# Loading and pacing of the last unit's key and value tiles in a two-layer cross-attention kernel

A Trainium2 kernel in Tile, reviewed for correctness before it was run.

## The reference

~~~python
import numpy as np
import jax
import jax.numpy as jnp
def _softmax(x, axis=-1):
    return jax.nn.softmax(x, axis=axis)
def _gelu(x):
    return jax.nn.gelu(x, approximate=True)
def _silu(x):
    return jax.nn.silu(x)
def _sigmoid(x):
    return jax.nn.sigmoid(x)
def _layernorm(x, axis=-1, eps=1e-05):
    m = jnp.mean(x, axis=axis, keepdims=True)
    v = jnp.var(x, axis=axis, keepdims=True)
    return (x - m) / jnp.sqrt(v + eps)
def _scatter_add(tgt, idx, src, axis=0):
    return tgt.at[idx].add(src)
def _segment_sum(src, seg, n):
    return jax.ops.segment_sum(src, seg, n)
kernel_name = 'mk_xattn_seq_d2_seqx_r2_f949a3'
def setup_inputs(seed: int=0):
    np.random.seed(seed)
    _w = jnp.asarray
    def _rec_inputs():
        import jax
        import jax.numpy as jnp
        _rk = jax.random.key(seed)
        x = -0.0001108 + 0.9999 * jax.random.normal(jax.random.fold_in(_rk, 1), (8, 100, 640), jnp.float32)
        _lenS = 100 - jax.random.randint(jax.random.fold_in(_rk, 7), (8,), 0, max(1, 100 // 4) + 1, jnp.int32)
        _lenS2 = 722 - jax.random.randint(jax.random.fold_in(_rk, 8), (8,), 0, max(1, 722 // 4) + 1, jnp.int32)
        _ctx_2048P = jax.random.normal(jax.random.fold_in(_rk, 11), (8, 16, 1024), jnp.float32)
        _ctx_2048c = jax.random.dirichlet(jax.random.fold_in(_rk, 511), 0.3 * jnp.ones((16,), jnp.float32), (8, 722))
        _ctx_2048t = jnp.einsum('bsk,bkd->bsd', _ctx_2048c, _ctx_2048P)
        _ctx_2048t = _ctx_2048t * jax.lax.rsqrt(jnp.mean(jnp.square(_ctx_2048t)) + 1e-12) * 0.953939
        ctx_2048 = -0.000395056 + 1.00006 * (_ctx_2048t + 0.3 * jax.random.normal(jax.random.fold_in(_rk, 611), (8, 722, 1024), jnp.float32))
        fside_S_0 = jax.random.uniform(jax.random.fold_in(_rk, 12), (100,), jnp.float32, 0.0, 0.999707)
        return (x, ctx_2048, fside_S_0)
    x, ctx_2048, fside_S_0 = _rec_inputs()
    def _L0_xattn_setup():
        import jax, jax.numpy as jnp
        import numpy as np
        NUM_HEADS = 20
        TEXT_LEN = 77
        IP_SCALE = 1.0
        def _attend(q, k, v, sm_scale):
            scores = jnp.einsum('bhsd,bhld->bhsl', q, k) * sm_scale
            probs = jax.nn.softmax(scores, axis=-1)
            return jnp.einsum('bhsl,bhld->bhsd', probs, v)
        def _split_heads(x, h):
            b, s, c = x.shape
            return x.reshape(b, s, h, c // h).transpose(0, 2, 1, 3)
        def _merge_heads(x):
            b, h, s, d = x.shape
            return x.transpose(0, 2, 1, 3).reshape(b, s, h * d)
        key = jax.random.key(seed)
        ks = jax.random.split(key, 8)
        B, S, C, CC, L = (8, 2048, 640, 1024, TEXT_LEN + 4)
        sd_q = 1.0 / np.sqrt(C)
        sd_kv = 1.0 / np.sqrt(CC)
        return {'hidden_states': jax.random.normal(ks[0], (B, S, C), jnp.float32), 'encoder_hidden_states': jax.random.normal(ks[1], (B, L, CC), jnp.float32), 'Wq': jax.random.normal(ks[2], (C, C), jnp.float32) * sd_q, 'Wk': jax.random.normal(ks[3], (C, CC), jnp.float32) * sd_kv, 'Wv': jax.random.normal(ks[4], (C, CC), jnp.float32) * sd_kv, 'Wk_ip': jax.random.normal(ks[5], (C, CC), jnp.float32) * sd_kv, 'Wv_ip': jax.random.normal(ks[6], (C, CC), jnp.float32) * sd_kv, 'Wo': jax.random.normal(ks[7], (C, C), jnp.float32) * sd_q, 'bo': jnp.zeros((C,), jnp.float32)}
    _L0_xattn_all = _L0_xattn_setup()
    _L0_xattn_in = {k: v for k, v in _L0_xattn_all.items() if k in ('Wq', 'Wk', 'Wv', 'Wk_ip', 'Wv_ip', 'Wo', 'bo')}
    del _L0_xattn_all
    def _L1_xattn_setup():
        import jax, jax.numpy as jnp
        import numpy as np
        import math
        HEADS = 20
        NUM_TOKENS = 4
        SEM_SCALE = 0.5
        IP_SCALE = 1.0
        TEXT_LEN = 77
        def _split_heads(x, B, H, D):
            return x.reshape(B, -1, H, D).transpose(0, 2, 1, 3)
        key = jax.random.key(seed)
        ks = jax.random.split(key, 10)
        B, S, C, CD = (4, 2048, 640, 1024)
        def g(k, shape, std=1.0):
            return jax.random.normal(k, shape, dtype=jnp.float32) * std
        return {'hidden_states': g(ks[0], (B, S, C)), 'encoder_hidden_states': g(ks[1], (B, TEXT_LEN + NUM_TOKENS, CD)), 'spatial_mask': jax.random.uniform(ks[2], (S,), dtype=jnp.float32), 'Wq': g(ks[3], (C, C), 1.0 / math.sqrt(C)), 'Wk': g(ks[4], (CD, C), 1.0 / math.sqrt(CD)), 'Wv': g(ks[5], (CD, C), 1.0 / math.sqrt(CD)), 'Wk_ip': g(ks[6], (CD, C), 1.0 / math.sqrt(CD)), 'Wv_ip': g(ks[7], (CD, C), 1.0 / math.sqrt(CD)), 'Wout': g(ks[8], (C, C), 1.0 / math.sqrt(C)), 'bout': jnp.zeros((C,), dtype=jnp.float32)}
    _L1_xattn_all = _L1_xattn_setup()
    _L1_xattn_in = {k: v for k, v in _L1_xattn_all.items() if k in ('Wq', 'Wk', 'Wv', 'Wk_ip', 'Wv_ip', 'Wout', 'bout')}
    del _L1_xattn_all
    return {'x': x, 'ctx_2048': ctx_2048, 'fside_S_0': fside_S_0, 'L0_xattn_Wq': _L0_xattn_in['Wq'], 'L0_xattn_Wk': _L0_xattn_in['Wk'], 'L0_xattn_Wv': _L0_xattn_in['Wv'], 'L0_xattn_Wk_ip': _L0_xattn_in['Wk_ip'], 'L0_xattn_Wv_ip': _L0_xattn_in['Wv_ip'], 'L0_xattn_Wo': _L0_xattn_in['Wo'], 'L0_xattn_bo': _L0_xattn_in['bo'], 'L1_xattn_Wq': _L1_xattn_in['Wq'], 'L1_xattn_Wk': _L1_xattn_in['Wk'], 'L1_xattn_Wv': _L1_xattn_in['Wv'], 'L1_xattn_Wk_ip': _L1_xattn_in['Wk_ip'], 'L1_xattn_Wv_ip': _L1_xattn_in['Wv_ip'], 'L1_xattn_Wout': _L1_xattn_in['Wout'], 'L1_xattn_bout': _L1_xattn_in['bout']}
def reference(x, ctx_2048, fside_S_0, L0_xattn_Wq, L0_xattn_Wk, L0_xattn_Wv, L0_xattn_Wk_ip, L0_xattn_Wv_ip, L0_xattn_Wo, L0_xattn_bo, L1_xattn_Wq, L1_xattn_Wk, L1_xattn_Wv, L1_xattn_Wk_ip, L1_xattn_Wv_ip, L1_xattn_Wout, L1_xattn_bout):
    import jax
    import jax.numpy as jnp
    def _L0_xattn_ref(hidden_states, encoder_hidden_states, Wq, Wk, Wv, Wk_ip, Wv_ip, Wo, bo):
        import jax, jax.numpy as jnp
        import numpy as np
        NUM_HEADS = 20
        TEXT_LEN = 77
        IP_SCALE = 1.0
        def _attend(q, k, v, sm_scale):
            scores = jnp.einsum('bhsd,bhld->bhsl', q, k) * sm_scale
            probs = jax.nn.softmax(scores, axis=-1)
            return jnp.einsum('bhsl,bhld->bhsd', probs, v)
        def _split_heads(x, h):
            b, s, c = x.shape
            return x.reshape(b, s, h, c // h).transpose(0, 2, 1, 3)
        def _merge_heads(x):
            b, h, s, d = x.shape
            return x.transpose(0, 2, 1, 3).reshape(b, s, h * d)
        residual = hidden_states
        B, S, C = hidden_states.shape
        H = NUM_HEADS
        D = C // H
        sm_scale = 1.0 / jnp.sqrt(jnp.asarray(D, hidden_states.dtype))
        text = encoder_hidden_states[:, :TEXT_LEN, :]
        ip = encoder_hidden_states[:, TEXT_LEN:, :]
        q = _split_heads(hidden_states @ Wq.T, H)
        k = _split_heads(text @ Wk.T, H)
        v = _split_heads(text @ Wv.T, H)
        out_text = _merge_heads(_attend(q, k, v, sm_scale))
        k_ip = _split_heads(ip @ Wk_ip.T, H)
        v_ip = _split_heads(ip @ Wv_ip.T, H)
        out_ip = _merge_heads(_attend(q, k_ip, v_ip, sm_scale))
        out = out_text + IP_SCALE * out_ip
        out = out @ Wo.T + bo
        return out + residual
    def _L1_xattn_ref(hidden_states, encoder_hidden_states, spatial_mask, Wq, Wk, Wv, Wk_ip, Wv_ip, Wout, bout):
        import jax, jax.numpy as jnp
        import numpy as np
        import math
        HEADS = 20
        NUM_TOKENS = 4
        SEM_SCALE = 0.5
        IP_SCALE = 1.0
        TEXT_LEN = 77
        def _split_heads(x, B, H, D):
            return x.reshape(B, -1, H, D).transpose(0, 2, 1, 3)
        B, S, C = hidden_states.shape
        D = C // HEADS
        scale = 1.0 / math.sqrt(D)
        residual = hidden_states
        text = encoder_hidden_states[:, :TEXT_LEN]
        ip = encoder_hidden_states[:, TEXT_LEN:]
        q = hidden_states @ Wq
        k_text = text @ Wk
        v_text = text @ Wv
        q_h = _split_heads(q, B, HEADS, D)
        k_h = _split_heads(k_text, B, HEADS, D)
        v_h = _split_heads(v_text, B, HEADS, D)
        logits = jnp.einsum('bhqd,bhkd->bhqk', q_h, k_h) * scale
        probs = jax.nn.softmax(logits, axis=-1)
        text_out = jnp.einsum('bhqk,bhkd->bhqd', probs, v_h)
        text_out = text_out.transpose(0, 2, 1, 3).reshape(B, S, C)
        ip_k = ip @ Wk_ip
        ip_v = ip @ Wv_ip
        ip_k_h = _split_heads(ip_k, B, HEADS, D)
        ip_v_h = _split_heads(ip_v, B, HEADS, D)
        scores = jnp.einsum('bhqd,bhkd->bhqk', q_h, ip_k_h) * scale
        text_probs = jax.nn.softmax(jnp.einsum('bqc,bkc->bqk', q, k_text) * scale, axis=-1)
        q_sem = jnp.einsum('bqk,bkc->bqc', text_probs, text)
        sem = jnp.einsum('bqc,bnc->bqn', q_sem, ip) * scale
        sem = jax.lax.stop_gradient(sem)
        fused = scores + SEM_SCALE * sem[:, None, :, :]
        ip_probs = jax.nn.softmax(fused, axis=-1)
        ip_probs = ip_probs * spatial_mask[None, None, :, None]
        ip_out = jnp.einsum('bhqk,bhkd->bhqd', ip_probs, ip_v_h)
        ip_out = ip_out.transpose(0, 2, 1, 3).reshape(B, S, C)
        hs = text_out + IP_SCALE * ip_out
        out = hs @ Wout + bout
        out = out + residual
        return out
    x = _L0_xattn_ref(x, ctx_2048, L0_xattn_Wq, L0_xattn_Wk, L0_xattn_Wv, L0_xattn_Wk_ip, L0_xattn_Wv_ip, L0_xattn_Wo, L0_xattn_bo)
    x = _L1_xattn_ref(x, ctx_2048, fside_S_0, L1_xattn_Wq, L1_xattn_Wk, L1_xattn_Wv, L1_xattn_Wk_ip, L1_xattn_Wv_ip, L1_xattn_Wout, L1_xattn_bout)
    return x
_drawn_inputs = setup_inputs
def setup_inputs(seed=0):
    import zlib
    import numpy as np
    out = dict(_drawn_inputs(seed))
    spreads = {'L0_xattn_bo': (0.0, 0.1), 'L1_xattn_bout': (0.0, 0.1)}
    factors = {}
    for name, (base, spread) in spreads.items():
        noise = np.random.default_rng([zlib.crc32(name.encode()), seed]).standard_normal(out[name].shape)
        drawn = base * np.exp(spread * noise) if base else spread * noise
        out[name] = jnp.asarray(drawn.astype(out[name].dtype))
    for name, factor in factors.items():
        out[name] = (out[name] * factor).astype(out[name].dtype)
    return out
~~~

## The kernel before

This version read memory that it had not written, or went out of bounds:

~~~text
RuntimeError: Attempt to read data for sbuf tensor k_15_2_16038 (id: 902) accessed memory that's potentially conflicting with
  - k_15_1_15880 (line 328, id: 896)
~~~

Parts that the change does not touch are left out, as marked.

~~~python
import math
from contextlib import ExitStack
import concourse.bass as bass
import concourse.tile as tile
from concourse import mybir
from concourse.masks import make_identity
from concourse._compat import with_exitstack
F32 = mybir.dt.float32
AF = mybir.ActivationFunctionType
ALU = mybir.AluOpType
AX = mybir.AxisListType
P = 128
B = 8
S = 100
C = 640
CC = 1024
NT = 77
NI = 645
NL = NI - 5 * P
NK = NI + NT
KA = 512
KB = NK - KA
H = 20
D = C // H
NC_ = C // P
NCC = CC // P
NTAIL = NL + NT
SCALE = 1.0 / math.sqrt(D)
SEM_SCALE = 0.5
NU = 2 * B
HC = C // 2
HK = NCC // 2
NB = 5
BLOCKS = [(j * P, (j + 1) * P if j < NB - 1 else NI) for j in range(NB)]
NX = NI - (NB - 1) * P
BIG = [(0, 256), (256, 512), (512, NI)]
PAIRS = [(2 * i, 2 * i + 1) for i in range(NU // 2 - 1)]
GROUPS = [list(p) for p in PAIRS] + [[NU - 2], [NU - 1]]
# ... lines 39 to 56 left out
):
    nc = tc.nc
    PSUM = bass.MemoryType.PSUM
    const = ctx.enter_context(tc.tile_pool(name="const", bufs=1))
    wpool = ctx.enter_context(tc.tile_pool(name="w", bufs=1))
    cpool = ctx.enter_context(tc.tile_pool(name="ctx", bufs=2))
    dram = ctx.enter_context(tc.tile_pool(name="scratch", bufs=1, space=bass.MemoryType.DRAM))
    kt_d = [[dram.tile([P, B * NT], F32, tag=f"kt{l}_{c}", name=f"kt_d{l}_{c}") for c in range(NC_)] for l in range(2)]
    vt_d = [dram.tile([B * NT, C], F32, tag=f"vt{l}", name=f"vt_d{l}") for l in range(2)]
    vl_d = [dram.tile([B * NL, C], F32, tag=f"vl{l}", name=f"vl_d{l}") for l in range(2)]
    x1_d = [dram.tile([P, 2, NC_, S], F32, tag=f"x1_{g}", name=f"x1_d{g}") for g in range(B // 2)]
    q_d = [
        [dram.tile([P, 2, NC_, S], F32, tag=f"q{l}_{g}", name=f"q_d{l}_{g}") for g in range(B // 2)] for l in range(2)
    ]
    k_d = [dram.tile([P, NC_, NI], F32, tag=f"k_{u}", name=f"k_d{u}") for u in range(NU)]
    v_d = [dram.tile([NB * P, C], F32, tag=f"v_{u}", name=f"v_d{u}") for u in range(NU)]
    g_d = [dram.tile([NT, NI], F32, tag=f"g_{b}", name=f"g_d{b}") for b in range(B)]
    ident = const.tile([P, P], F32, tag="ident", name="ident")
    make_identity(nc, ident)
    bias_sb = const.tile([P, 2, NC_], F32, tag="bias", name="bias_sb")
    mask_sb = const.tile([S, 2], F32, tag="mask", name="mask_sb")
    nc.vector.memset(mask_sb[:, 0:1], 1.0)
    W = {}
# ... lines 80 to 84 left out
    def load_quarter(kind, rows, n, i, j):
        t = wpool.tile([P, HK, n], F32, tag=f"w{kind}{i}{j}", name=f"w{kind}{i}{j}")
        nc.sync.dma_start(t, rows[:, HK * i : HK * (i + 1), n * j : n * (j + 1)])
        W[kind, f"b{i + 1}{j + 1}"] = t
    def weight_sums(kind, n, engines):
        b11, b12, b21, b22 = (W[kind, f"b{x}"] for x in ("11", "12", "21", "22"))
        t2, t3, t4 = (wpool.tile([P, HK, n], F32, tag=f"w{kind}t{x}", name=f"w{kind}t{x}") for x in (2, 3, 4))
# ... lines 92 to 99 left out
    def load_wk(src):
        load_quarters("k", src, 2 * P)
        W["k", 4] = wpool.tile([P, NCC, P], F32, tag="wk4", name="wk4")
        nc.sync.dma_start(W["k", 4], src.rearrange("(k p) n -> p k n", p=P)[:, :, 4 * P :])
    def load_x(us, n0, n1):
        t = cpool.tile([P, 2, NCC, NX], F32, tag="x", name=f"x_{us[0]}_{n0}")
# ... lines 106 to 108 left out
    def product_ps(name):
        return pj[0].tile([P, 512], F32, tag="pj", name=name)
# ... lines 111 to 145 left out
    WHICH = {1: "b11", 2: "b21", 3: "b22", 4: "t4", 5: "t1", 6: "t2", 7: "t3"}
# ... lines 147 to 152 left out
    TH = B * NT // 2
    TR = TH - 2 * P
    with ExitStack() as es:
        fp = es.enter_context(tc.tile_pool(name="first", bufs=1))
        pj.append(es.enter_context(tc.tile_pool(name="ps_first", bufs=8, space=PSUM)))
        xt = fp.tile([P, B, NC_, S], F32, tag="x", name="xt")
        wq0 = []
        nc.sync.dma_start(xt[:, :4], x_t[:, :4])
        for k in range(NC_):
            t = fp.tile([P, C], F32, tag="wq", name=f"wq0_{k}", bufs=NC_)
# ... lines 163 to 165 left out
        text = fp.tile([P, NCC, B * NT], F32, tag="text", name="text")
# ... lines 167 to 172 left out
        left_sb = fp.tile([P, NCC, B * NL], F32, tag="left", name="left_sb")
# ... lines 174 to 176 left out
        for c in range(NC_):
            t = fp.tile([P, B * S], F32, tag="q", name=f"q0_{c}", bufs=2)
# ... lines 179 to 193 left out
        st = fp.tile([P, 4, HK, TH], F32, tag="s", name="s_text")
# ... lines 195 to 198 left out
        def text_k(l):
            t = fp.tile([P, 2, 512], F32, tag="ev", name=f"kt4_{l}", bufs=2)
# ... lines 201 to 208 left out
            nc.gpsimd.dma_start(kt_d[l][4].rearrange("p (h n) -> p h n", h=2), t[:, :, :TH])
            for r in range(2):
                t = fp.tile([P, 2, 2, C // 2], F32, tag="evs", name=f"kt_{l}_{r}", bufs=2)
                def product(ps, which, go_on, r=r):
                    for k in range(HK):
                        nc.tensor.matmul(
                            ps[:, :TH], lhsT=W["k", WHICH[which]][:, k, r * P : (r + 1) * P],
                            rhs=sums[which][:, k, :],
                            start=(k == 0 and not go_on), stop=(k == HK - 1), skip_group_check=True,
                        )
                for f in seven(
                    f"pskt_{l}_{r}", product, tuple(t[:, h, m, :TH] for h in range(2) for m in range(2))
                ):
                    f()
                for m in range(2):
                    nc.gpsimd.dma_start(
                        kt_d[l][2 * m + r].rearrange("p (h n) -> p h n", h=2), t[:, :, m, :TH]
                    )
        def text_v(l):
            t = fp.tile([P, 2, 512], F32, tag="ev", name=f"vtr_{l}", bufs=2)
            for m in range(2):
                ps = product_ps(f"psvtr_{l}_{m}")
                for k in range(NCC):
                    for h in range(2):
                        nc.tensor.matmul(
                            ps[64 * h : 64 * h + TR, :HC], lhsT=text[:, k, TH * h + 2 * P : TH * (h + 1)],
                            rhs=W["v", f"b{k // HK + 1}{m + 1}"][:, k % HK],
                            start=(k == 0), stop=(k == NCC - 1),
                        )
                for h in range(2):
                    nc.scalar.copy(t[64 * h : 64 * h + TR, m, :HC], ps[64 * h : 64 * h + TR, :HC])
            for h in range(2):
                nc.gpsimd.dma_start(
                    vt_d[l][h * TH + 2 * P : (h + 1) * TH, :].rearrange("r (m n) -> r m n", m=2),
                    t[64 * h : 64 * h + TR, :, :HC],
                )
        def text_v_blocks(l):
            for r in range(2):
                t = fp.tile([P, 2, 2, HC], F32, tag="evs", name=f"vt_{l}_{r}", bufs=2)
                def product(ps, which, go_on, r=r):
                    for k in range(HK):
                        nc.tensor.matmul(
                            ps[:, :HC], lhsT=sums[which][:, k, r * P : (r + 1) * P], rhs=W["v", WHICH[which]][:, k, :],
                            start=(k == 0 and not go_on), stop=(k == HK - 1), skip_group_check=True,
                        )
                for f in seven(f"psvt_{l}_{r}", product, tuple(t[:, h, m] for h in range(2) for m in range(2))):
                    f()
                for h in range(2):
                    nc.gpsimd.dma_start(
                        vt_d[l][h * TH + r * P : h * TH + (r + 1) * P, :].rearrange("r (m n) -> r m n", m=2), t[:, h]
                    )
        wl = {}
        def load_left(l):
            for k in range(NCC):
                wl[l, k] = fp.tile([P, C], F32, tag="wl", name=f"wl_{l}_{k}", bufs=NCC)
                nc.sync.dma_start(wl[l, k], wvi[l][k * P : (k + 1) * P, :])
        def left_v(l):
            ps = product_ps(f"psvl_{l}")
            for k in range(NCC):
                for m in range(2):
                    nc.tensor.matmul(
                        ps[64 * m : 64 * m + B * NL, :HC], lhsT=left_sb[:, k, :],
                        rhs=wl[l, k][:, m * HC : (m + 1) * HC],
                        start=(k == 0), stop=(k == NCC - 1),
                    )
            t = fp.tile([P, HC], F32, tag="evl", name=f"vl_{l}", bufs=1)
            for m in range(2):
                rows = slice(64 * m, 64 * m + B * NL)
                nc.scalar.copy(t[rows], ps[rows, :HC])
                nc.gpsimd.dma_start(vl_d[l][:, m * HC : (m + 1) * HC], t[rows])
        def sums_of(kind):
            weight_sums(kind, {"v": HC, "k": 2 * P}[kind], (nc.vector, nc.gpsimd))
        with tc.manual_schedule(engines={mybir.EngineType.PE}):
            sums_of("k")
            text_k(0)
            load_wk(wkt[1])
            text_v(0)
            sums_of("v")
            load_left(0)
            text_v_blocks(0)
            load_wv(wvt[1])
            sums_of("k")
            text_k(1)
            load_wk(wki[0])
            left_v(0)
            text_v(1)
            sums_of("v")
            load_left(1)
            text_v_blocks(1)
            load_wv(wvi[0])
            sums_of("k")
            left_v(1)
    ps_sc = ctx.enter_context(tc.tile_pool(name="ps_sc", bufs=1, space=PSUM))
    ps_pt = ctx.enter_context(tc.tile_pool(name="ps_pt", bufs=2, space=PSUM))
    pj[0] = ctx.enter_context(tc.tile_pool(name="ps_pj", bufs=2, space=PSUM))
    spool = ctx.enter_context(tc.tile_pool(name="sums", bufs=1))
    opool = ctx.enter_context(tc.tile_pool(name="made", bufs=2))
    kpool = ctx.enter_context(tc.tile_pool(name="k", bufs=2))
    vpool = ctx.enter_context(tc.tile_pool(name="v", bufs=2))
    tpool = ctx.enter_context(tc.tile_pool(name="tail", bufs=2))
    ppool = ctx.enter_context(tc.tile_pool(name="p", bufs=2))
    stat = ctx.enter_context(tc.tile_pool(name="stat", bufs=3))
    one = ctx.enter_context(tc.tile_pool(name="one", bufs=1))
    ks, vs, qs_, vts, sems, texts, kt5 = {}, {}, {}, {}, {}, {}, {}
    group_of = {u: (g, us.index(u)) for g, us in enumerate(GROUPS) for u in us}
    hsg, resg = {}, {}
    def load_q(u):
        l, b = divmod(u, B)
        t = tpool.tile([P, NC_, S], F32, tag="q", name=f"q_{u}")
        nc.sync.dma_start(t, q_d[l][b // 2][:, b % 2])
        qs_[u] = t
    def load_vt(u):
        l, b = divmod(u, B)
        t = tpool.tile([NTAIL, C], F32, tag="vt", name=f"vt_{u}")
        nc.sync.dma_start(t[:NL], vl_d[l][b * NL : (b + 1) * NL, :])
        nc.sync.dma_start(t[NL:], vt_d[l][b * NT : (b + 1) * NT, :])
        vts[u] = t
    def load_k(u, c):
        l, b = divmod(u, B)
        t = kpool.tile([P, NK], F32, tag="k", name=f"k_{u}_{c}")
        if u < LAST or c < 2:
            nc.sync.dma_start(t[:, :NI], k_d[u][:, c, :])
        nc.sync.dma_start(t[:, NI:], kt_d[l][c][:, b * NT : (b + 1) * NT])
        ks[u, c] = t
    def load_v(u, c):
        t = vpool.tile([P, NB, P], F32, tag="v", name=f"v_{u}_{c}")
        nc.sync.dma_start(t, v_d[u].rearrange("(j p) n -> p j n", p=P)[:, :, c * P : (c + 1) * P])
        vs[u, c] = t
    def load_sem(u):
        b = u % B
        t = one.tile([P, NC_, NT], F32, tag="kt5", name=f"kt5_{u}")
        for c in range(NC_):
            nc.sync.dma_start(t[:, c, :], kt_d[1][c][:, b * NT : (b + 1) * NT])
        kt5[u] = t
    def load_g(u):
        t = one.tile([NT, NI], F32, tag="g", name=f"g_{u}")
        nc.sync.dma_start(t, g_d[u % B])
        texts[u] = t
    def load_res(g):
        us = GROUPS[g]
        l, b = divmod(us[0], B)
        t = one.tile([P, 2, NC_, S], F32, tag="res", name=f"res_{g}")
        n = len(us)
        if l == 0:
            nc.sync.dma_start(t[:, :n], x_t[:, b : b + n])
        else:
            nc.sync.dma_start(t[:, :n], x1_d[b // 2][:, b % 2 : b % 2 + n])
        resg[g] = t
    def pair_tasks(us):
        l = us[0] // B
        tasks, xs = [], {}
        if l:
            text = {}
            def load_text():
                text[0] = one.tile([P, NCC, 2 * NT], F32, tag="textt", name=f"textt_{us[0]}")
                b = us[0] % B
                nc.sync.dma_start(text[0], text_t.rearrange("k p n -> p k n")[:, :, b * NT : (b + 2) * NT])
            tasks.append((0.0, load_text))
        for j, (n0, n1) in enumerate(BLOCKS):
            n = n1 - n0
            sums, vo, ko = {}, {}, {}
            def begin(j=j, n=n, sums=sums, vo=vo, ko=ko):
                if j == 0:
                    xs[0] = load_x(us, *BLOCKS[0])
                if j + 1 < NB:
                    xs[j + 1] = load_x(us, *BLOCKS[j + 1])
                x = xs[j][:, :, :, :n]
                t = spool.tile([P, 4, HK, NX], F32, tag="s", name=f"s_{us[0]}_{j}")
                a11, a12, a21, a22 = (x[:, i, HK * h : HK * (h + 1)] for i in range(2) for h in range(2))
                sums.update(token_sums(a11, a12, a21, a22, *(t[:, i, :, :n] for i in range(4))))
                vo[0] = opool.tile([P, 2, C], F32, tag="vo", name=f"vo_{us[0]}_{j}")
                ko[0] = opool.tile([P, 2, NC_, NX], F32, tag="ko", name=f"ko_{us[0]}_{j}")
            def last_k(j=j, n=n, ko=ko):
                ps = product_ps(f"psk4_{us[0]}_{j}")
                for k in range(NCC):
                    nc.tensor.matmul(
                        ps[:, : 2 * n], lhsT=W["k", 4][:, k, :], rhs=xs[j][:, :, k, :n],
                        start=(k == 0), stop=(k == NCC - 1),
                    )
                nc.scalar.copy(ko[0][:, :, 4, :n], ps[:, : 2 * n].rearrange("p (i n) -> p i n", i=2))
            def text_by_image(i, j=j, n0=n0, n=n):
                ps = product_ps(f"psg_{us[i]}_{j}")
                for k in range(NCC):
                    nc.tensor.matmul(
                        ps[:NT, :n], lhsT=text[0][:, k, i * NT : (i + 1) * NT], rhs=xs[j][:, i, k, :n],
                        start=(k == 0), stop=(k == NCC - 1),
                    )
                t = one.tile([NT, NX], F32, tag="gst", name=f"gst_{us[i]}_{j}", bufs=2)
                nc.scalar.copy(t[:, :n], ps[:NT, :n])
                nc.gpsimd.dma_start(g_d[us[i] % B][:, n0 : n0 + n], t[:, :n])
            def v_product(ps, which, go_on, sums=sums):
                for k in range(HK):
                    nc.tensor.matmul(
                        ps[:, :HC], lhsT=sums[which][:, k, :P], rhs=W["v", WHICH[which]][:, k, :],
                        start=(k == 0 and not go_on), stop=(k == HK - 1), skip_group_check=True,
                    )
            def k_product(ps, which, go_on, sums=sums, n=n):
                for r in range(2):
                    for k in range(HK):
                        nc.tensor.matmul(
                            ps[:, r * n : (r + 1) * n],
                            lhsT=W["k", WHICH[which]][:, k, r * P : (r + 1) * P], rhs=sums[which][:, k, :],
                            start=(r == 0 and k == 0 and not go_on), stop=(k == HK - 1), skip_group_check=True,
                        )
            def v_step(i, j=j, vo=vo, made={}, v_product=v_product):
                if i == 0:
                    o = vo[0]
                    made[j] = seven(
                        f"psv_{us[0]}_{j}", v_product, (o[:, 0, :HC], o[:, 0, HC:], o[:, 1, :HC], o[:, 1, HC:])
                    )
                made[j][i]()
                if i == 6:
                    for h, u in enumerate(us):
                        nc.gpsimd.dma_start(v_d[u][j * P : (j + 1) * P, :], vo[0][:, h])
            def k_step(i, j=j, n0=n0, n=n, ko=ko, made={}, k_product=k_product):
                if i == 0:
                    o = ko[0]
                    made[j] = seven(
                        f"psk_{us[0]}_{j}", k_product,
                        tuple(o[:, h, 2 * m : 2 * m + 2, :n] for h in range(2) for m in range(2)),
                    )
                made[j][i]()
                if i == 6:
                    for h, u in enumerate(us):
                        nc.gpsimd.dma_start(k_d[u][:, :, n0 : n0 + n], ko[0][:, h, :, :n])
            tasks.append((0.0, begin))
            tasks.append((3.6, last_k))
            if l:
                tasks += [(1.8, lambda i=i, f=text_by_image: f(i)) for i in range(2)]
            steps = [
                [(2.15, lambda i=i, f=v_step: f(i)) for i in range(7)],
                [(1.8, lambda i=i, f=k_step: f(i)) for i in range(7)],
            ]
            if us[0] == 0 and j == 0:
                v_sums = (0.0, lambda: weight_sums("v", HC, (nc.vector, nc.gpsimd)))
                tasks += steps[1][:4] + [v_sums] + steps[1][4:] + steps[0]
            else:
                tasks += steps[0] + steps[1]
        return tasks
    def big_block(u, m):
        n0, n1 = BIG[m]
        if m < 2:
            t = cpool.tile([P, NCC, 2 * NX], F32, tag="x", name=f"x_{u}_{n0}")
        else:
            t = spool.tile([P, NCC, 2 * NX], F32, tag="s", name=f"x_{u}_{n0}")
# ... lines 454 to 467 left out
    def single_tasks(u):
        tasks, xs, text = [], {}, {}
        def begin():
# ... lines 471 to 473 left out
            text[0] = one.tile([P, NCC, 2 * NT], F32, tag="textt", name=f"textt_{u}")
            nc.sync.dma_start(text[0][:, :, :NT], text_t.rearrange("k p n -> p k n")[:, :, b * NT : (b + 1) * NT])
        def k_one(c, m):
            n0, n1 = BIG[m]
            t = opool.tile([P, 256], F32, tag="ko", name=f"ko1_{u}_{c}_{m}")
            plain_product(t[:, : n1 - n0], n1 - n0, wk_plain(c), lambda k: xs[m][:, k, : n1 - n0], f"psk1_{u}_{c}_{m}")
            nc.gpsimd.dma_start(k_d[u][:, c, n0:n1], t[:, : n1 - n0])
        def v_one(j, h):
            t = opool.tile([P, HC], F32, tag="vo", name=f"vo1_{u}_{j}_{h}")
# ... lines 483 to 488 left out
        def text_one(m):
            n0, n1 = BIG[m]
            t = one.tile([NT, 2 * NX], F32, tag="gst", name=f"gst_{u}_{m}", bufs=2)
# ... lines 492 to 503 left out
    LAST = NU - 1
    def last_tasks():
        u, b = LAST, LAST % B
        xs, wv, text = {}, {}, {}
        def begin():
            for m in range(3):
                xs[m] = big_block(u, m)
            text[0] = one.tile([P, NCC, 2 * NT], F32, tag="textt", name=f"textt_{u}")
            nc.sync.dma_start(text[0][:, :, :NT], text_t.rearrange("k p n -> p k n")[:, :, b * NT : (b + 1) * NT])
            for c, (tag, n) in enumerate((("wvt2", HC), ("wvt3", HC), ("wvt4", HC), ("wkt2", 2 * P), ("wkt3", 2 * P))):
                t = wpool.tile([P, HK, n], F32, tag=tag, name=f"wvl_{c}")
# ... lines 515 to 519 left out
        def text_one(m):
            n0, n1 = BIG[m]
            t = one.tile([NT, 2 * NX], F32, tag="gst", name=f"gst_{u}_{m}", bufs=2)
# ... lines 523 to 527 left out
        def k_one(c, m):
            n0, n1 = BIG[m]
            n = n1 - n0
            if c < 3:
                dst = opool.tile([P, 256], F32, tag="ko", name=f"ko1_{u}_{c}_{m}")[:, :n]
# ... lines 533 to 539 left out
        def v_one(c, j):
            if c < 3:
                dst = opool.tile([P, P], F32, tag="vo", name=f"vo1_{u}_{c}_{j}")
            else:
                if j == 0:
                    vs[u, c] = vpool.tile([P, NB, P], F32, tag="v", name=f"v_{u}_{c}")
# ... lines 546 to 559 left out
    def sem_logits(u):
        ps = ps_pt.tile([P, 512], F32, tag="pt", name=f"psm1_{u}")
# ... lines 562 to 565 left out
        st = stat.tile([S, 3], F32, tag="sst", name=f"sst_{u}", bufs=2)
        tp = one.tile([S, NT], F32, tag="tp", name=f"tp_{u}")
# ... lines 568 to 572 left out
    def sem_transpose(u):
        ps = ps_pt.tile([P, 512], F32, tag="pt", name=f"psm2_{u}")
        nc.tensor.transpose(ps[:NT, :S], sem_state[u], ident[:S, :S])
        tpt = one.tile([NT, S], F32, tag="tpt", name=f"tpt_{u}")
        nc.scalar.copy(tpt, ps[:NT, :S])
        sem_state[u] = tpt
    def sem_scores(u, g):
        if g == 0:
            sems[u] = tpool.tile([S, NI], F32, tag="sem", name=f"sem_{u}")
        n0, n1 = ((0, 323), (323, NI))[g]
        ps = ps_pt.tile([P, 512], F32, tag="pt", name=f"psm4_{u}_{g}")
# ... lines 584 to 586 left out
    def load_wo(kind, src, g):
        for c in range(NC_):
            t = wpool.tile([P, NC_, P], F32, tag="wo", name=f"{kind}_{g}_{c}", bufs=2)
            nc.sync.dma_start(t, src.rearrange("(k p) n -> p k n", p=P)[:, :, c * P : (c + 1) * P])
            wos[kind, g, c] = t
    def out_piece(g, c):
# ... lines 593 to 595 left out
        ps = ps_pt.tile([P, 512], F32, tag="pt", name=f"pso_{g}_{c}")
# ... lines 597 to 610 left out
    def q_piece(g, c):
        if c == 0:
            qst[g] = one.tile([P, 2, NC_, S], F32, tag="qst", name=f"qst_{g}")
        ps = ps_pt.tile([P, 512], F32, tag="pt", name=f"psq1_{g}_{c}")
# ... lines 615 to 625 left out
    def last_out_weights():
        for i, (tag, n) in enumerate((("wv00", HC), ("wv10", HC), ("wv11", HC))):
            t = wpool.tile([P, HK, n], F32, tag=tag, name=f"wol_{i}").rearrange("p a n -> p (a n)")
# ... lines 629 to 640 left out
                    last_ps[0][:, c * S : (c + 1) * S], lhsT=last_w[c][:, k, :], rhs=hsg[len(GROUPS) - 1][:, 0, k, :],
                    start=(k == 0 and c == 0), stop=(k == NC_ - 1), skip_group_check=True,
                )
    def last_out_begin():
        last_ps.append(product_ps("pso_last"))
        last_out(range(NC_ - 1))
    def last_out_end():
        last_out([NC_ - 1])
        r = resg[len(GROUPS) - 1][:, 0].rearrange("p c s -> p (c s)")
        nc.vector.tensor_tensor(r, last_ps[0][:, : NC_ * S], r, ALU.add)
        nc.sync.dma_start(out[B - 1], resg[len(GROUPS) - 1][:, 0])
    pr, stats, sct = {}, {}, {}
    def scores(u, c, part):
        k0, k1 = ((0, KA), (KA, NK))[part]
        if part == 0:
            pr[u, c] = ppool.tile([S, 4, NK], F32, tag="p", name=f"p_{u}_{c}")
            stats[u, c] = stat.tile([S, 14, 4], F32, tag="st", name=f"st_{u}_{c}")
        sc = ps_sc.tile([P, 4, 512], F32, tag="sc", name=f"sc_{u}_{c}_{part}")
        for i in range(4):
            rows = slice(32 * i, 32 * i + 32)
            nc.tensor.matmul(
                sc[:S, i, : k1 - k0], lhsT=qs_[u][rows, c, :], rhs=ks[u, c][rows, k0:k1], start=True, stop=True
            )
        p, st, l = pr[u, c], stats[u, c], u // B
        n = min(k1, NI) - k0
        if l == 0:
            nc.vector.tensor_reduce(st[:, part, :], sc[:S, :, :n], AX.X, ALU.max, negate=True)
        for i in range(4):
            if l == 0:
                img, sign = sc[:S, i, :n], 1.0
            else:
                img, sign = p[:, i, k0 : k0 + n], -1.0
                nc.vector.tensor_tensor_reduce(
                    out=img, in0=sc[:S, i, :n], in1=sems[u][:, k0 : k0 + n], scale=-1.0, scalar=3.0e38,
                    op0=ALU.add, op1=ALU.min, accum_out=st[:, part, i : i + 1],
                )
            nc.scalar.activation(
                p[:, i, k0 : k0 + n], img, AF.Exp, bias=st[:, part, i : i + 1], scale=sign,
                accum_out=st[:, 3 + part, i : i + 1],
            )
        if part == 0:
            return
        nc.vector.tensor_reduce(st[:, 2, :], sc[:S, :, n:KB], AX.X, ALU.max, negate=True)
        for i in range(4):
            nc.scalar.activation(
                p[:, i, NI:], sc[:S, i, n:KB], AF.Exp, bias=st[:, 2, i : i + 1], accum_out=st[:, 5, i : i + 1]
            )
        lo, f, rz, mul = st[:, 6, :], st[:, 7:9, :], st[:, 9:11, :], st[:, 11:13, :]
        nc.vector.tensor_tensor(lo, st[:, 0, :], st[:, 1, :], ALU.min)
        nc.vector.tensor_tensor(f, lo.unsqueeze(1).to_broadcast([S, 2, 4]), st[:, 0:2, :], ALU.subtract)
        nc.scalar.activation(f, f, AF.Exp)
        nc.vector.tensor_tensor(st[:, 3:5, :], st[:, 3:5, :], f, ALU.mult)
        nc.vector.tensor_tensor(st[:, 4, :], st[:, 3, :], st[:, 4, :], ALU.add)
        nc.vector.reciprocal(rz, st[:, 4:6, :])
        nc.vector.scalar_tensor_tensor(
            mul, f, mask_sb[:, l : l + 1], rz[:, 0:1, :].to_broadcast([S, 2, 4]), ALU.mult, ALU.mult
        )
        for i in range(4):
            nc.scalar.activation(p[:, i, :KA], p[:, i, :KA], AF.Copy, scale=mul[:, 0, i : i + 1])
        nc.vector.tensor_tensor(
            p[:, :, KA:NI], p[:, :, KA:NI], mul[:, 1, :].unsqueeze(2).to_broadcast([S, 4, NI - KA]), ALU.mult
        )
        nc.vector.tensor_tensor(
            p[:, :, NI:], p[:, :, NI:], rz[:, 1, :].unsqueeze(2).to_broadcast([S, 4, NT]), ALU.mult
        )
    pts = {}
    def transposes(u, c, j):
        if j == 0:
            pts[u, c] = one.tile([P, 6, 4 * S], F32, tag="pt", name=f"pt_{u}_{c}")
        rows = P if j < 5 else NTAIL
        ps = ps_pt.tile([P, 512], F32, tag="pt", name=f"pspt_{u}_{c}_{j}")
        for i in range(4):
            nc.tensor.transpose(
                ps[:rows, i * S : (i + 1) * S], pr[u, c][:, i, j * P : j * P + rows], ident[:S, :S]
            )
        dst, src = pts[u, c][:rows, j, :], ps[:rows, : 4 * S]
        if j % 3 == 2:
            nc.scalar.copy(dst, src)
        else:
            nc.vector.tensor_copy(dst, src)
    def values(u, c):
        g, at = group_of[u]
        if c == 0 and at == 0:
            hsg[g] = one.tile([P, 2, NC_, S], F32, tag="hs", name=f"hs_{g}")
        pt = pts[u, c]
        ps = ps_pt.tile([P, 512], F32, tag="pt", name=f"pv_{u}_{c}")
        for j in range(6):
            for i in range(4):
                if j < 5:
                    lhs = vs[u, c][:, j, i * D : (i + 1) * D]
                else:
                    lhs = vts[u][:, (4 * c + i) * D : (4 * c + i + 1) * D]
                rows = P if j < 5 else NTAIL
                nc.tensor.matmul(
                    ps[32 * i : 32 * i + 32, :S], lhsT=lhs, rhs=pt[:rows, j, i * S : (i + 1) * S],
                    start=(j == 0), stop=(j == 5),
                )
        nc.vector.tensor_copy(hsg[g][:, at, c, :], ps[:, :S])
    AHEAD = 1.2
    def second_weights(kind):
        (load_wv if kind == "v" else load_wk)({"v": wvi, "k": wki}[kind][1])
        weight_sums(kind, {"v": HC, "k": 2 * P}[kind], (nc.gpsimd, nc.gpsimd))
    def production():
        plan = []
        for i in range(1, len(PAIRS)):
            tasks = pair_tasks(PAIRS[i])
            if i == B // 2 - 1:
                at = max(n for n, (t, _) in enumerate(tasks) if t == 2.15) + 1
                tasks = tasks[:at] + [(0.0, lambda: second_weights("v"))] + tasks[at:]
                tasks.append((0.0, lambda: second_weights("k")))
            plan.append((10 * (i - 1) - AHEAD, 10 * i - AHEAD, tasks))
        def plain_weights():
            for kind, src, n in (("v", wvi[1], HC), ("k", wki[1], 2 * P)):
                load_quarter(kind, src.rearrange("(k p) n -> p k n", p=P), n, 0, 1)
        n = 5 * (NU - 4)
        plan.append((n - AHEAD, n + 10 - AHEAD, [(0.0, plain_weights)] + single_tasks(NU - 2)))
        g, k, v = last_tasks()
        n = 5 * LAST
        plan.append((n - 5 - AHEAD, n - 1, g + k[0] + v[0] + k[1] + v[1]))
        plan.append((n - 1, n + 1, k[2] + v[2]))
        plan += [(n + 1.5, n + 2.5, k[3]), (n + 2.5, n + 3.5, k[4]), (n + 3.5, n + 4.5, v[3]), (n + 4.5, n + 5, v[4])]
        return [(at, f) for a, b, tasks in plan for at, f in spread(a, b, tasks)]
    def spread(a, b, tasks):
        parts = [(max(a, n), min(b, n + 1)) for n in range(math.floor(a), math.ceil(b))]
        own = [(hi - lo) * (5.3 + small_time(math.floor(lo))) for lo, hi in parts]
        total = sum(t for t, _ in tasks)
        level = (total + sum(own)) / (b - a)
        while True:
            room = [max(0.0, level * (hi - lo) - o) for (lo, hi), o in zip(parts, own)]
            if sum(room) <= total * 1.001:
                break
            level *= 0.999
        placed, done, i, before = [], 0.0, 0, 0.0
        scale = sum(room) / total
        for t, f in tasks:
            at = done * scale
            while i < len(parts) - 1 and at >= before + room[i]:
                before += room[i]
                i += 1
            lo, hi = parts[i]
            placed.append((lo + (hi - lo) * min(1.0, (at - before) / max(room[i], 1e-9)), f))
            done += t
        return placed
    def small_time(n):
        if not 0 <= n < NC_ * NU:
            return 0.0
        u, p = divmod(n, NC_)
        return sum(t for fs in small_work(u, p) for t, _ in fs)
    def small_work(u, p):
        at = [[] for _ in range(4)]
        if NU > u + 1 >= B:
            w = u + 1
            if p == 3:
                at[2].append((0.9, lambda: sem_logits(w)))
            if p == 4:
                at[0].append((0.2, lambda: sem_transpose(w)))
                at[2].append((0.6, lambda: sem_scores(w, 0)))
                at[3].append((0.6, lambda: sem_scores(w, 1)))
        g = next((g for g, us in enumerate(GROUPS) if us[-1] == u - 1), None)
        if g is not None and p == 1:
            for i, c in enumerate(range(NC_)):
                at[(0, 0, 1, 2, 3)[i]].append((0.85 * len(GROUPS[g]), lambda c=c: out_piece(g, c)))
        if g is not None and g < B // 2 and p == 2:
            for i, c in enumerate(range(NC_)):
                at[(0, 0, 1, 2, 3)[i]].append((1.7, lambda c=c: q_piece(g, c)))
        return at
    def loads(u, p):
        g = next((g for g, us in enumerate(GROUPS) if us[-1] == u - 1), None)
        if p == 0:
            for i, us in enumerate(GROUPS):
                if us[-1] == u:
                    load_res(i)
            if g is not None:
                load_wo("o", wo[GROUPS[g][0] // B], g)
        if p == 1 and g is not None and g < B // 2:
            load_wo("q", wq[1], g)
        if p == 2 and u + 1 < NU:
            load_vt(u + 1)
            load_q(u + 1)
            if u + 1 >= B:
                load_sem(u + 1)
    with tc.manual_schedule(engines={mybir.EngineType.PE}):
        for _, f in pair_tasks(PAIRS[0]):
            f()
        load_q(0)
        load_vt(0)
        load_k(0, 0)
        todo = production()
        done = [0]
        def make(until):
            while done[0] < len(todo) and todo[done[0]][0] < until:
                todo[done[0]][1]()
                done[0] += 1
        def between(n, a, b, small):
            for i, (_, f) in enumerate(small):
                make(n + a + (b - a) * (i + 1) / (len(small) + 1))
                f()
            make(n + b)
        make(0.0)
        last = None
        for u in range(NU):
            for p in range(NC_):
                n = NC_ * u + p
                at = small_work(u, p)
                loads(u, p)
                scores(u, p, 0)
                between(n, 0.0, 0.4, at[0])
                if last:
                    transposes(*last, 0)
                    transposes(*last, 1)
                between(n, 0.4, 0.6, at[1])
                if p == 4 and NU > u + 1 >= B:
                    load_g(u + 1)
                if last:
                    transposes(*last, 2)
                    transposes(*last, 3)
                scores(u, p, 1)
                between(n, 0.6, 0.85, at[2])
                if u < LAST or p < 3:
                    load_v(u, p)
                nu, np_ = (u, p + 1) if p < 4 else (u + 1, 0)
                if nu < LAST or nu == LAST and np_ < 3:
                    load_k(nu, np_)
                if last:
                    transposes(*last, 4)
                    transposes(*last, 5)
                between(n, 0.85, 1.0, at[3])
                if last:
                    values(*last)
                last = (u, p)
                if n == NC_ * NU - 2:
                    last_out_weights()
        last_out_begin()
        for j in range(0, 6, 2):
            transposes(*last, j)
        values(*last)
        last_out_end()
def kernel(
    x, ctx_2048, fside_S_0,
    L0_xattn_Wq, L0_xattn_Wk, L0_xattn_Wv, L0_xattn_Wk_ip, L0_xattn_Wv_ip, L0_xattn_Wo, L0_xattn_bo,
    L1_xattn_Wq, L1_xattn_Wk, L1_xattn_Wv, L1_xattn_Wk_ip, L1_xattn_Wv_ip, L1_xattn_Wout, L1_xattn_bout,
):
# ... lines 883 to 888 left out
    def given(name, a):
        a = np.ascontiguousarray(a)
        arrays[name] = a
        return nc.dram_tensor(name, a.shape, mybir.dt.from_np(a.dtype), kind="ExternalInput").ap()
# ... lines 893 to 911 left out
    out = nc.dram_tensor("out_0", (B, P, NC_, S), F32, kind="ExternalOutput").ap()
# ... lines 913 to 918 left out
~~~

## The change

The last (layer, batch) unit, u = 15, computes key and value chunks 0 to 2 ahead of time and passes them through DRAM scratch. Chunks 3 and 4 go straight into the attention's SBUF tiles. The change makes `load_k` fetch the image columns of chunk 2 from scratch, as it does for chunks 0 and 1. It also moves the production windows of `k[3]`, `k[4]`, `v[3]` and `v[4]`, so that a direct tile is first written once a slot of its two-buffer pool is due to be free.

~~~diff
--- before.py
+++ after.py
@@ -325,9 +325,9 @@
         vts[u] = t
     def load_k(u, c):
         l, b = divmod(u, B)
         t = kpool.tile([P, NK], F32, tag="k", name=f"k_{u}_{c}")
-        if u < LAST or c < 2:
+        if u < LAST or c < 3:
             nc.sync.dma_start(t[:, :NI], k_d[u][:, c, :])
         nc.sync.dma_start(t[:, NI:], kt_d[l][c][:, b * NT : (b + 1) * NT])
         ks[u, c] = t
     def load_v(u, c):
@@ -757,9 +757,14 @@
         g, k, v = last_tasks()
         n = 5 * LAST
         plan.append((n - 5 - AHEAD, n - 1, g + k[0] + v[0] + k[1] + v[1]))
         plan.append((n - 1, n + 1, k[2] + v[2]))
-        plan += [(n + 1.5, n + 2.5, k[3]), (n + 2.5, n + 3.5, k[4]), (n + 3.5, n + 4.5, v[3]), (n + 4.5, n + 5, v[4])]
+        plan += [
+            (n + 1.65, n + 2.65, k[3]),
+            (n + 2.65, n + 3.4, k[4]),
+            (n + 3.4, n + 4.3, v[3]),
+            (n + 4.3, n + 5, v[4]),
+        ]
         return [(at, f) for a, b, tasks in plan for at, f in spread(a, b, tasks)]
     def spread(a, b, tasks):
         parts = [(max(a, n), min(b, n + 1)) for n in range(math.floor(a), math.ceil(b))]
         own = [(hi - lo) * (5.3 + small_time(math.floor(lo))) for lo, hi in parts]
~~~

## The check

The check is the build for the chip, then a run in the instruction-level simulator with its race detector on. The run must end, and the outputs must be finite and agree with the reference within bounds. The ways it can end:

A. it passes
B. a data race: two accesses to the same memory (SBUF, PSUM or DRAM) that nothing orders, a PSUM bank conflict among them
C. a semaphore race: a wait that different increments can meet, or an increment or clear that is not ordered with a wait and can change what the wait sees
D. deadlock or hang: instructions wait on each other for ever, whether the build finds the cycle, the simulator stops, or the run times out
E. NaN or inf turns up in an output or on the way
F. wrong values: finite, but they differ from the reference by more than the check allows
G. a read of memory that was never written or still holds another tile's data, or an access out of bounds
H. the build refuses the kernel: no space, an operand or instruction that the hardware rules do not allow, or a check of the builder such as low-precision accumulation
I. the chip stops the program with an error

## The review, before the run

**The earlier error.** `k_one` sends chunks `c < 3` to an `opool` tile. The main loop calls `load_k` for `np_ < 3`, but `load_k` fetched image columns only for `c < 2`. `k_15_2` therefore held only its 77 text columns, and `scores(15, 2, 0)` read bytes still belonging to `k_15_1`. With `if u < LAST or c < 3` the three conditions agree. For c = 3, 4 only the text is loaded, which fits `k_one` filling the image columns.

**Is `k_d[15][:, 2, :]` written before it is read?** n = 5·15 = 75. `k[2] + v[2]` is spread over 74..76, so all of it is emitted by `make(76.0)`. `load_k(15, 2)` comes after `make(76.85)`. Chunks 0 and 1 use the same scratch path, and the old run had passed them. Tile orders the scratch write against the read.

**K slots (`bufs=2`).**
- `k_15_0` is last read by `scores(15,0,1)` in trip 75, and `k_15_1` by `scores(15,1,1)` in trip 76.
- `k[3]` starts at 76.65. `make(76.6)` skips it and `make(76.725)`, after `scores(15,1,1)`, can take it. `k_15_3` gets the slot of `k_15_0`, and `load_k(15,2)` then gets that of `k_15_1`.
- If `spread` finds no room in trip 76, `k_15_3` starts at 77.0. The two tiles then swap slots, and both slots are already free.
- `k[4]` starts at 77.65, after `make(77.6)` and `scores(15,2,1)`. `k_15_4` takes the slot of `k_15_2` while `k_15_3` stays live.
- The old start of 77.5 put its first write before `scores(15,2,1)` in PE order. The new window removes that wait on later PE work.

**Deadlock through PSUM.** `ps_pj` has two buffers and PE order is fixed. A chain would need product evacuations waiting for a K slot that later PE work frees. Every slot needed is now freed by earlier PE instructions, so the chain does not close.

**Produced before use.** `k[3]` ends by 77.65 and its first score is trip 78. `k[4]` ends by 78.4 and is read in trip 79. `v[3]` ends by 79.3 and `values(15,3)` closes trip 79. `v[4]` ends before 80, `make(80.0)` drains it, and `values(15,4)` follows the loop. The windows are consecutive, so the in-order `todo` list delays nothing.

**V slots (`bufs=2`).** `v_15_3` starts at 78.4. `make(78.4)` is strict, so it falls to `make(78.6)`. `values(15,1)` ended in trip 77, so a slot is free beside `v_15_2`. `v_15_4` starts at 79.3, after `values(15,2)` in trip 78.

**Column coverage.** `BIG` covers 0..645 and the text DMA covers 645..722, so a direct K tile is fully written.

**PSUM at the end.** `pso_last` holds 5·100 = 500 fp32 columns in one bank. Only its first matmul sets `start`. As the Trainium skill's PSUM page says, later groups' first matmuls then find clear bits and overwrite, so the packing holds. PE writes finish before the vector add through a tracked dependency.

**Weights.** `last_out_weights` reuses `wv00`, `wv10` and `wv11` after trip 78. Their plain-product use ended with unit 14, at 68.8. The final V chunks appear to use the `wvl` tiles, which sit in other tags.

**Numerics.** The maths is untouched fp32. The split softmax rescales by `exp(lo - st)` with non-positive arguments, and both sums are positive.

**Least trusted place.** The omitted rest of `k_one` must store c = 2 to `k_d` and load text for c = 3, 4. The old run stopped before chunks 3 and 4 were read, so that tail has no evidence from a run. The visible conditions all point the right way.

A 86%, B 2%, C 1%, D 3%, E 1%, F 3%, G 3%, H 1%, I 0%.

Forecast: A

## The result

The version read memory that it had not written, or went out of bounds.

~~~text
RuntimeError: Attempt to read data for sbuf tensor pt_15_4_16601 (id: 920) accessed memory that's potentially conflicting with
  - pt_15_3_16446 (line 709, id: 919)
~~~

## The repair

A later version passed the same check. Against the failing version:

~~~diff
--- before.py
+++ after.py
@@ -870,19 +870,19 @@
                     transposes(*last, 4)
                     transposes(*last, 5)
                 between(n, 0.85, 1.0, at[3])
                 if last:
                     values(*last)
                 last = (u, p)
                 if n == NC_ * NU - 2:
                     last_out_weights()
         last_out_begin()
-        for j in range(0, 6, 2):
+        for j in range(6):
             transposes(*last, j)
         values(*last)
         last_out_end()
 def kernel(
     x, ctx_2048, fside_S_0,
     L0_xattn_Wq, L0_xattn_Wk, L0_xattn_Wv, L0_xattn_Wk_ip, L0_xattn_Wv_ip, L0_xattn_Wo, L0_xattn_bo,
     L1_xattn_Wq, L1_xattn_Wk, L1_xattn_Wv, L1_xattn_Wk_ip, L1_xattn_Wv_ip, L1_xattn_Wout, L1_xattn_bout,
 ):
     import numpy as np
~~~

## Why

The fault is in the closing lines after the main loop, which the change did not touch:

`for j in range(0, 6, 2):`
`    transposes(*last, j)`
`values(*last)`

One call of `transposes(u, c, j)` fills one block. It makes four transposes into a PSUM tile and copies them to `pts[u, c][:rows, j, :]`. Nothing in it touches block j + 1. `values` reads all six blocks: `for j in range(6):` with `rhs=pt[:rows, j, i * S : (i + 1) * S]`. Inside the main loop the six calls are written out in pairs (0 and 1, 2 and 3, 4 and 5), so every chunk handled there is complete. The closing loop steps by two and makes one call per step, so it fills blocks 0, 2 and 4 only.

**How the message arises.** The loop has NC_·NU = 80 trips. In trip 79, u = 15 and p = 4, and `last` is (15, 3). That trip makes all six blocks of `pt_15_3` and runs `values(15, 3)`. Then `last` becomes (15, 4) and the loop ends.

The tile comes from `one.tile([P, 6, 4 * S], F32, tag="pt", ...)` in a pool with `bufs=1`. `pt_15_4` therefore takes over the slot of `pt_15_3`.

A block is 400 fp32, or 1600 bytes per partition. The closing loop writes bytes 0–1599, 3200–4799 and 6400–7999. Bytes 1600–3199, 4800–6399 and, in the first 82 rows, 8000–9599 are read without having been written for `pt_15_4`. They still belong to `pt_15_3`.

The matmuls of `values` for j = 0 read a written block. In code order the first bad read is j = 1. The tool reports a read of `pt_15_4_16601` that conflicts with `pt_15_3_16446`, as expected. It does not say which block was read.

**Relation to the earlier failure.** The closing loop was the same in the version before. That run stopped at the read of `k_15_2`, which `scores(15, 2, 0)` makes in trip 77, before the closing lines in PE order. The `c < 3` condition in `load_k` gives chunk 2 its image columns. The new run no longer stops there and reaches the next incomplete tile. So the change did not bring this fault in; it uncovered it.

**The repair.** `for j in range(6):` adds the calls for j = 1, 3 and 5. Every block that `values` reads is then written for `pt_15_4` first. This cures the fault: the missing transposes are now made, and the check is not merely quieted. It is the only line that differs from the version that passed.

**What has nothing to do with it.** The new windows for `k[3]`, `k[4]`, `v[3]` and `v[4]` and the condition in `load_k` feed the K and V tiles, not `pts`. Both stand unchanged in the version that passed.

**Not settled.** No run shown here has the `c < 3` fix with the old windows, so whether the new windows were needed is not run.

## On a chip

It would do harm on a chip by the code: `values(15, 4)` would multiply blocks 1, 3 and 5 by whatever the slot holds, most likely the chunk 3 probabilities left by `pt_15_3`. The result would be finite and wrong, and since `last_out` sums over every chunk of `hs`, the error would spread over the whole of `out[B - 1]` with no error raised. This rests on the code and the tool's message; no chip run is shown.

## The review in hindsight

The gap lies beside "`make(80.0)` drains it, and `values(15,4)` follows the loop." That step stands: it settled the value operand `v_15_4`. No step checked that the other operand, `pts[15, 4]`, was complete. The review covers K tiles, V tiles, weights and the PSUM bank of `pso_last`, but never asks who writes each block of the `pt` tile for the last chunk.

The printed code was enough to show it. `transposes` writes `pts[u, c][:rows, j, :]` for a single j. The main loop calls it six times per chunk. The closing loop `for j in range(0, 6, 2):` calls it three times, while `values` runs `for j in range(6):`. Counting three writes against six reads finds the fault before any run, and `bufs=1` on `one` says whose bytes are left in the gaps.

The review did note that "The old run stopped before chunks 3 and 4 were read, so that tail has no evidence from a run." That was the right region. But it placed its least trust in the omitted rest of `k_one` instead of walking the visible closing lines. Its account of the `k_15_2` fault and its cure is consistent with the run, which got past that read.

## What to carry to other kernels

When a run stops at its first bad read, the code that would have run after it is untested by that run, so a fix for that read calls for a fresh walk through all the code behind it, unchanged lines included. Check the epilogue of a software-pipelined loop against the loop body by counting: the blocks one helper call writes, times the calls made, against the blocks the consumer reads. Where a tile reuses an earlier tile's slot, a skipped block holds whatever was left there.
